# A change to a kernel

A Trainium2 kernel in raw Bass. Each change is traced through the code before it is run; then its result is given, and at the end why.

## The inputs

From the reference program:

~~~python
kernel_name = 'mk_adaln_ffn_d2_seqx_r8_5d5998'
~~~

The reference program's inputs, by name, type and shape:

~~~text
x: float32 [64, 32, 512]
itok_B_8_3872: int32 [64]
itok_B_2_6: int32 [64]
L0_cond_log_dt: float32 [32]
L0_cond_C: float32 [32, 64, 2]
L0_cond_log_A_real: float32 [32, 64]
L0_cond_A_imag: float32 [32, 64]
L0_cond_D: float32 [32]
L0_ffn_weight: float32 [512, 512]
L0_ffn_lora_A: float32 [8, 512, 16]
L0_ffn_lora_B: float32 [8, 16, 512]
L0_ffn_gw1: float32 [32, 512]
L0_ffn_gb1: float32 [32]
L0_ffn_ln_gamma: float32 [32]
L0_ffn_ln_beta: float32 [32]
L0_ffn_gw2: float32 [8, 32]
L0_ffn_gb2: float32 [8]
L1_cond_W_gate: float32 [1376, 512]
L1_cond_W_up: float32 [1376, 512]
L1_cond_W_down: float32 [512, 1376]
L1_cond_A_gate: float32 [1, 16, 16, 512]
L1_cond_B_gate: float32 [1, 16, 1376, 16]
L1_cond_A_up: float32 [1, 16, 16, 512]
L1_cond_B_up: float32 [1, 16, 1376, 16]
L1_cond_A_down: float32 [1, 16, 16, 1376]
L1_cond_B_down: float32 [1, 16, 512, 16]
L1_ffn_gate_w: float32 [16, 512]
L1_ffn_w_gate_up: float32 [16, 256, 512]
L1_ffn_w_down: float32 [16, 512, 128]
L1_ffn_shared_w_gate_up: float32 [1024, 512]
L1_ffn_shared_w_down: float32 [512, 512]
~~~

## The kernel

This version passes the check below. Parts that the changes do not touch are left out, as marked.

~~~python
import concourse.bass as bass
from concourse import mybir
from contextlib import ExitStack
F32 = mybir.dt.float32
F32R = mybir.dt.float32r
I32 = mybir.dt.int32
U32 = mybir.dt.uint32
ALU = mybir.AluOpType
ACT = mybir.ActivationFunctionType
AX_X = mybir.AxisListType.X
P = 128
B, H, D = 64, 32, 512
N = B * H
DC = D // P
NS = 64
RL, QL = 32, D // 32
NT, TW = N // 512, 512
NJ = N // P
BT = TW // H
E0, R0, G0 = 8, 16, 32
# ... lines 21 to 25 left out
E1, I1, S1 = 16, 128, 512
SC = S1 // P
NB = -(-((2 * N + E1 * (P - 1)) // P) // 4) * 4
# ... lines 29 to 38 left out
MAGIC = 12582912.0
# ... lines 40 to 42 left out
def conditioned_blocks(nc, x_heads, s4_par, s4_d, lens, adapters, w0, gw1, gb1_d, lng_d, lnb_d,
                       gw2, gb2_d, w_la, w_st, w_bd, w_sh, gw_d, w_eg, w_ed, out):
    ctx = ExitStack()
    with ctx:
        def sem(name):
            return ctx.enter_context(nc.semaphore(name))
        base = -(-nc.sbuf_base // 32) * 32
        ctx.enter_context(nc.sbuf_tensor("arena", [P, 206 * 256], F32))
        def at(name, kb, cols, dt=F32):
            return nc.alloc_sbuf_tensor_at(name, [P, cols], dt, offset=base + int(kb * 1024))
        bank = [ctx.enter_context(nc.psum_tensor(f"bank{i}", [P, 512], F32)) for i in range(8)]
        ident = at("ident", 0, P)
        ones = at("ones", 0.5, P)
        before = at("before", 1, P)
# ... lines 57 to 59 left out
        slot_u = at("slot_u", 3.25, 2 * NJ, U32)
        gate1 = at("gate1", 3.375, 2 * NJ)
        blk_e = at("blk_e", 3.5, NB, I32)
        tok_id = at("tok_id", 3.75, NJ, U32)
        slot_tok = at("slot_tok", 3.875, NB, U32)
        gwT = at("gwT", 4.25, DC * E1)
        gw1T = at("gw1T", 4.5, DC * G0)
        gb1 = at("gb1", 5, G0)
        lng = at("lng", 5.125, G0)
        lnb = at("lnb", 5.25, G0)
        gb2 = at("gb2", 5.375, E0)
# ... lines 71 to 78 stand in the diff
        y_lo = at("y_lo", 80, DC * TW, F32R)
        toep = at("toep", 88, 2 * CH * D)
# ... lines 81 to 86 left out
        kx = at("kx", 147, 2 * H, I32)
        len_i = at("len_i", 147.25, B, I32)
        ad_i = at("ad_i", 147.5, B, I32)
# ... lines 90 to 93 left out
        a_int = at("a_int", 148.375, AC, I32)
# ... lines 95 to 106 left out
        d_pad = at("d_pad", 185, H * RL)
        d_row = at("d_row", 189, H)
        fine_t = at("fine_t", 190.25, FW)
        zeros = at("zeros", 189.25, P)
        phase = at("phase", 189.75, 2)
        hh = at("hh", 140, NJ * G0)
        hq = at("hq", 142, NJ * G0)
        hT = at("hT", 144, 4 * P)
        rs = at("rs", 146, 8 * NJ)
        ga = at("ga", 146.5, NJ * E0)
        mv = at("mv", 147, NJ * 8)
        mi = at("mi", 147.5, NJ * 8, U32)
        i2 = at("i2", 148, 2 * NJ)
        oh = at("oh", 148.125, 2 * NJ * E0)
        wk = at("wk", 149.125, 2 * NJ * E0)
        cn = at("cn", 150.125, 2 * E0)
        w_te = at("w_te", 150.25, NJ * E0)
        w_exp = at("w_exp", 190, NJ * E0 * R0)
        wT = at("wT", 152, N)
# ... lines 126 to 130 left out
        x1T = at("x1T", 174, NT * DC * TW)
        cT = at("cT", 8, NT * DC * TW)
# ... lines 133 to 152 left out
        sw_hi = at("sw_hi", 70, 2 * SH_W, F32R)
        sw_lo = at("sw_lo", 82, 2 * SH_W, F32R)
        sw_raw = at("sw_raw", 94, 2 * SH_W)
        eg = at("eg", 106, E1 * DC * 2 * I1)
        ed = at("ed", 170, E1 * D)
        lgt = at("lgt", 170, NJ * E1)
        mv1 = at("mv1", 171, NJ * 8)
        mi1 = at("mi1", 171.5, NJ * 8, U32)
        j2 = at("j2", 172, 2 * NJ)
        dl = at("dl", 172.125, 2 * NJ)
        oh1 = at("oh1", 172.5, 2 * NJ * E1)
        ohs = at("ohs", 174.5, NJ * E1)
        sc_a = at("sc_a", 175.5, NJ * E1)
        sc_b = at("sc_b", 176.5, NJ * E1)
        pos1 = at("pos1", 177.5, NJ * E1)
# ... lines 168 to 174 stand in the diff
        c_tok = at("c_tok", 190, 4 * D)
        xg = at("xg", 40, 4 * D)
# ... lines 177 to 185 left out
        x1_dram = nc.dram_tensor("x1_dram", (N, D), F32, kind="Internal").ap()
        c_dram = nc.dram_tensor("c_dram", (N, D), F32, kind="Internal").ap()
        y_dram = nc.dram_tensor("y_dram", (NB * P, D), F32, kind="Internal").ap()
        st_dram = nc.dram_tensor("st_dram", (NB * P, 1), U32, kind="Internal").ap()
# ... lines 190 to 227 left out
        const_done = sem("const_done")
        conv_done = sem("conv_done")
        conv_free = sem("conv_free")
        w0_split = sem("w0_split")
        w0_hi_done = sem("w0_hi_done")
        h_ready = sem("h_ready")
        var_done = sem("var_done")
        sqrt_done = sem("sqrt_done")
        h_norm = sem("h_norm")
        hT_ready = sem("hT_ready")
# ... lines 238 to 243 left out
        w_ready = sem("w_ready")
        wexp_done = sem("wexp_done")
# ... lines 246 to 276 left out
        acthi_done = sem("acthi_done")
        act_split = sem("act_split")
        td_ready = sem("td_ready")
        c_ready = sem("c_ready")
        c_evac = sem("c_evac")
        lgt_ready = sem("lgt_ready")
        ctok_ready = sem("ctok_ready")
# ... lines 284 to 292 stand in the diff
        sw_hi_done = sem("sw_hi_done")
        sw_split = sem("sw_split")
# ... lines 295 to 325 left out
        def over_lags(col, n):
# ... lines 327 to 332 stand in the diff
                   sup_ready: 1, ssilu_done: 1, sprod_done: 1, base_done: 4, sw_split: 4,
# ... lines 334 to 337 left out
        def _(sp):
# ... lines 339 to 342 left out
            sp.dma_start(gw1T[:, :], gw1).then_inc(small_in, 16)
            sp.dma_start(gwT[:, :], gw_d).then_inc(small_in, 16)
# ... lines 345 to 349 left out
            for i in range(4):
                sp.dma_start(gw2bd[G0 * i:G0 * (i + 1), E0 * i:E0 * (i + 1)], gw2).then_inc(small_in, 16)
            sp.dma_start(kpad[:, D:KPW], zeros[0:H, :]).then_inc(kpad_out, 16)
            sp.dma_start(st_dram.rearrange("(p b) o -> p (b o)", p=P), zeros[:, 0:NB].bitcast(U32)).then_inc(list_zero, 16)
# ... lines 354 to 363 left out
            sp.wait_ge(wT_evac, NT)
            sp.dma_start(la_raw[:, :], w_la).then_inc(la_in, 16)
            sp.dma_start(bd_raw[:, :], w_bd).then_inc(bd_in, 16)
            sp.wait_ge(x1_ready, 4 * NT)
# ... lines 368 to 372 left out
            sp.wait_ge(st_used, NT * FC + 2)
            with sp.Fori(0, NT // 2) as it:
                for s in range(2 * SC):
# ... lines 376 to 378 left out
                    if s % SC == 2:
                        sp.wait_ge(csplit, it * 2 * DC + (s // SC + 1) * DC)
                        sp.dma_start(cT[:, bass.ds((it * 2 + s // SC) * (DC * TW), DC * TW)]
# ... lines 382 to 384 left out
            with sp.Fori(0, NB // 4) as it:
# ... lines 386 to 394 left out
        def _(pool):
# ... lines 396 to 400 left out
            def link(ins):
# ... lines 402 to 407 stand in the diff
            g.iota(a_int[:, :], pattern=[[P, AC]], base=0, channel_multiplier=1).then_inc(iota_done, 1)
# ... lines 409 to 415 left out
            link(g.affine_select(out=d_row[0:QL, :], in_=d_row[0:QL, :], compare_op=ALU.is_ge, fill=0.0, base=1 - QL,
# ... lines 417 to 425 left out
            link(g.memset(ident[:, :], 0.0))
            link(g.affine_select(out=ident[:, :], in_=ident[:, :], compare_op=ALU.not_equal, fill=1.0, base=0,
# ... lines 428 to 431 left out
            link(g.iota(e_iota[:, :], pattern=[[1, E1]], base=0, channel_multiplier=0, **allow))
# ... lines 433 to 450 stand in the diff
            for q in c_out:
# ... lines 452 to 455 left out
            for b in range(NB):
                if b >= 4:
                    pool.wait_ge(xgT_ready, b - 3)
                g.indirect_dma_start(out=xg[:, (b % 4) * D:(b % 4 + 1) * D], out_offset=None, in_=c_dram,
                                     in_offset=bass.IndirectOffsetOnAxis(slot_tok[:, b:b + 1], 0),
                                     bounds_check=N - 1).then_inc(xg_in[b % 4], 16)
            for q in y_out:
                pool.wait_ge(q, 16 * (NB // 4 + 1))
            for j in range(NJ):
# ... lines 465 to 467 left out
                g.indirect_dma_start(out=y1[:, u * D:(u + 1) * D], out_offset=None, in_=y_dram,
                                     in_offset=bass.IndirectOffsetOnAxis(slot_u[:, j:j + 1], 0),
                                     bounds_check=NB * P - 1).then_inc(y1_in[u], 16)
                if j >= 4:
                    pool.wait_ge(fma2_done, j - 3)
                g.indirect_dma_start(out=y2[:, u * D:(u + 1) * D], out_offset=None, in_=y_dram,
                                     in_offset=bass.IndirectOffsetOnAxis(slot_u[:, NJ + j:NJ + j + 1], 0),
                                     bounds_check=NB * P - 1).then_inc(y2_in[u], 16)
        @block.scalar
        def _(act):
# ... lines 478 to 482 left out
            a.activation(smv(TANH), smv(AR), ACT.Tanh, scale=0.5).then_inc(tanh_done, 1)
            act.wait_ge(ang_ready, 1)
            a.activation(sn[:, :], ang[:, :], ACT.Sin).then_inc(sin_done, 1)
            a.activation(sh[:, :], ang[:, FW:AW], ACT.Sin, scale=0.5).then_inc(sin_done, 1)
# ... lines 487 to 489 left out
            a.copy(w0_hi[:, :], w0_raw[:, :]).then_inc(w0_hi_done, 1)
            def split_y(t):
                act.wait_ge(y_used, t + 1)
                for c in range(DC):
                    a.copy(y_hi[:, c * TW:(c + 1) * TW], yT[:, bass.ds(t * TW + c * N, TW)]).then_inc(yhi_done, 1)
            act.wait_ge(conv_free, 2 * NG + 4)
            split_y(0)
            act.wait_ge(var_done, 1)
# ... lines 498 to 503 stand in the diff
            def finish_tile(t):
                act.wait_ge(tf_done, t + 2)
                a.copy(t_hi[:, :], t_f[:, :]).then_inc(thi_done, 1)
                if t is not NT - 1:
                    split_y(t + 1)
                else:
                    act.wait_ge(la_in, 16)
                    a.copy(la_hi[:, :], la_raw[:, :]).then_inc(la_hi_done, 1)
                    act.wait_ge(bd_in, 16)
                    a.copy(bd_hi[:, :], bd_raw[:, :]).then_inc(bd_hi_done, 1)
                for m in range(DC):
                    act.wait_ge(x1t_done, t * 4 + (m + 5))
                    a.copy(x1T[:, bass.ds(t * (DC * TW) + m * TW, TW)], x1_t[:, m * TW:(m + 1) * TW]).then_inc(x1t_copied, 1)
                for s in range(4):
                    act.wait_ge(x1tok_ready, t * 4 + (s + 2))
                    act.wait_ge(x1_out[s], t * 16 + 16)
                    a.copy(x1_tok[:, s * D:(s + 1) * D], bank[s % 2][:, :]).then_inc(x1tok_evac, 1)
                    act.wait_ge(x1tok_evac, t * 4 + (s + 3))
                    act.dma_start(x1_dram[bass.ds(t * TW + s * P, P), :], x1_tok[:, s * D:(s + 1) * D]).then_inc(x1_out[s], 16)
            with act.Fori(0, NT - 1) as t:
                finish_tile(t)
            finish_tile(NT - 1)
            def down_lora_hi(it, u):
                for q in range(AC):
                    act.wait_ge(taf_done, it * (2 * LQ) + (LQ * u + 2 * AC + q + 1))
                    a.copy(td_hi[:, q * TW:(q + 1) * TW], ta_f[:, :]).then_inc(tahi_done, 1)
            def evac_c(it, u):
                for m in range(DC):
                    act.wait_ge(c_ready, it * (2 * DC) + (u * DC + m + 1))
                    a.copy(cT[:, bass.ds((it * 2 + u) * (DC * TW) + m * TW, TW)], bank[m][:, :]).then_inc(c_evac, 1)
            def split_x(t):
                for c in range(DC):
                    a.copy(x_hi[:, c * TW:(c + 1) * TW], x1T[:, bass.ds(t * (DC * TW) + c * TW, TW)]).then_inc(xhi_done, 1)
            def hi_gate_up(it, s):
# ... lines 538 to 540 left out
                a.copy(st_hi[:, b * ST_W:b * ST_W + GU], st_raw[:, b * ST_W:b * ST_W + GU]).then_inc(st_hi_done, 1)
            with act.Fori(0, NT // 2) as it:
                for u in range(2):
# ... lines 544 to 551 left out
                    for q in range(2 * AC):
                        act.wait_ge(taf_done, it * (2 * LQ) + (LQ * u + q + 1))
                        a.copy(ta_hi[:, q * TW:(q + 1) * TW], ta_f[:, :]).then_inc(tahi_done, 1)
                    for f in range(FC):
# ... lines 556 to 558 left out
                        a.copy(st_hi[:, b * ST_W + GU:(b + 1) * ST_W],
# ... lines 560 to 566 left out
                        a.copy(act_hi[:, b * TW:(b + 1) * TW], prod_s[:, :]).then_inc(acthi_done, 1)
                down_lora_hi(it, 1)
# ... lines 569 to 582 stand in the diff
                act.wait_ge(sup_ready, it * (2 * SC) + max(s, 1))
                a.copy(sw_hi[:, b * SH_W:b * SH_W + SGU], sw_raw[:, b * SH_W:b * SH_W + SGU]).then_inc(sw_hi_done, 1)
            with act.Fori(0, NT // 2) as it:
                shared_hi_gate_up(it, 0)
                for u in range(2):
                    t = it * 2 + u
                    act.wait_ge(sup_ready, it * (2 * SC) + (u * SC + 1))
                    for c in range(DC):
                        a.copy(x_hi[:, c * TW:(c + 1) * TW], cT[:, bass.ds(t * (DC * TW) + c * TW, TW)]).then_inc(chi_done, 1)
                    for i in range(SC):
# ... lines 593 to 597 left out
                        a.copy(sw_hi[:, b * SH_W + SGU:(b + 1) * SH_W],
# ... lines 599 to 602 left out
                        a.copy(act_hi[:, b * TW:(b + 1) * TW], prod_s[:, :]).then_inc(sacthi_done, 1)
            def evac_x(b4, u, k):
                act.wait_ge(xgT_ready, b4 + (u + 1))
                a.copy(xgT[:, (u % 4) * D:(u % 4 + 1) * D], bank[u % 2][:, :]).then_inc(xgT_evac, 1)
# ... lines 607 to 622 left out
        def _(dve):
            v = nc.vector
            count = [0]
            def link(ins):
                count[0] += 1
                ins.then_inc(dve_step, 1)
                dve.wait_ge(dve_step, count[0])
# ... lines 630 to 707 left out
            link(v.tensor_scalar(a_int[:, :], a_int[:, :], 4, None, ALU.logical_shift_right))
# ... lines 709 to 717 left out
            v.tensor_tensor(w0_lo[:, :], w0_raw[:, :], w0_hi[:, :].bitcast(F32), ALU.subtract).then_inc(w0_split, 1)
            mask_h = mask_len[:, :].rearrange("p (m b) -> p m b", m=DC).unsqueeze(1).broadcast_to([P, 2, DC, B])
            y_heads = yT[:, :].rearrange("p (m b h) -> p h m b", m=DC, b=B)
# ... lines 721 to 727 left out
            def split_y(t):
                for c in range(DC):
                    cs = slice(c * TW, (c + 1) * TW)
                    dve.wait_ge(yhi_done, t * DC + (c + 1))
# ... lines 732 to 743 stand in the diff
            link(v.tensor_reduce(rsv(MU), h3(hh[:, :]), AX_X, ALU.add))
            link(v.tensor_scalar(rsv(MU), rsv(MU), 1.0 / G0, None, ALU.mult))
            link(v.tensor_tensor(h3(hh[:, :]), h3(hh[:, :]), over_k(rsv(MU), G0), ALU.subtract))
            link(v.tensor_tensor(hq[:, :], hh[:, :], hh[:, :], ALU.mult))
            link(v.tensor_reduce(rsv(VAR), h3(hq[:, :]), AX_X, ALU.add))
            v.tensor_scalar(rsv(VAR), rsv(VAR), 1.0 / G0, 1e-5, ALU.mult, ALU.add).then_inc(var_done, 1)
# ... lines 750 to 755 left out
            link(v.tensor_tensor(h3(hh[:, :]), h3(hh[:, :]), over_k(rsv(RC), G0), ALU.mult))
            link(v.tensor_tensor(h3(hh[:, :]), h3(hh[:, :]), over_j(lng[:, :]), ALU.mult))
            link(v.tensor_tensor(h3(hh[:, :]), h3(hh[:, :]), over_j(lnb[:, :]), ALU.add))
# ... lines 759 to 762 left out
            link(v.tensor_tensor(h3(ga[:, :]), h3(bank[2][:, 0:NJ * E0]), over_j(gb2[:, :]), ALU.add))
            for j in range(NJ):
                last = v.max(mv[:, 8 * j:8 * j + 8], ga[:, E0 * j:E0 * j + E0])
            link(last)
            for j in range(NJ):
                last = v.max_index(mi[:, 8 * j:8 * j + 8], mv[:, 8 * j:8 * j + 8], ga[:, E0 * j:E0 * j + E0])
# ... lines 769 to 772 left out
            v.tensor_tensor(rsv(DL), mv3[:, 0, :], mv3[:, 1, :], ALU.subtract).then_inc(dl_ready, 1)
            v.tensor_tensor(oh[:, :].rearrange("p (x e) -> p x e", e=E0),
                            i2[:, :].unsqueeze(2).broadcast_to([P, 2 * NJ, E0]),
                            e_iota[:, 0:E0].unsqueeze(1).broadcast_to([P, 2 * NJ, E0]), ALU.is_equal).then_inc(oh_ready, 1)
# ... lines 777 to 780 left out
            link(v.tensor_tensor(wk[:, :].rearrange("p (x e) -> p x e", e=E0), oh[:, :].rearrange("p (x e) -> p x e", e=E0),
                                 i2[:, :].unsqueeze(2).broadcast_to([P, 2 * NJ, E0]), ALU.mult))
            dve.wait_ge(cnt_ready, 1)
            link(v.tensor_reduce(cn[:, :].rearrange("p (k e) -> p k e", k=2),
                                 bank[2][:, NJ * E0:3 * NJ * E0].rearrange("p (k j e) -> p k e j", k=2, j=NJ), AX_X, ALU.add))
            link(v.tensor_scalar(cn[:, :], cn[:, :], float(CAP0), 1.0 / R0, ALU.is_le, ALU.mult))
            for k in range(2):
# ... lines 788 to 793 stand in the diff
                v.tensor_tensor(t_f[:, :], bank[3][:, :], wT[:, bass.ds(t * TW, TW)], ALU.mult).then_inc(tf_done, 1)
                dve.wait_ge(thi_done, t + 1)
                v.tensor_tensor(t_lo[:, :], t_f[:, :], t_hi[:, :].bitcast(F32), ALU.subtract).then_inc(tsplit, 1)
                if t is not NT - 1:
                    split_y(t + 1)
                else:
                    dve.wait_ge(la_hi_done, 1)
                    v.tensor_tensor(la_lo[:, :], la_raw[:, :], la_hi[:, :].bitcast(F32), ALU.subtract).then_inc(la_split, 1)
                    dve.wait_ge(bd_hi_done, 1)
                    v.tensor_tensor(bd_lo[:, :], bd_raw[:, :], bd_hi[:, :].bitcast(F32), ALU.subtract).then_inc(bd_split, 1)
                dve.wait_ge(x1tok_ready, t * 4 + 1)
                for m in range(DC):
                    dve.wait_ge(x1_ready, t * DC + (m + 1))
                    dve.wait_ge(x1t_copied, t * DC + (m + 1))
                    v.tensor_tensor(x1_t[:, m * TW:(m + 1) * TW].rearrange("p (b g h) -> p b g h", g=NG, h=CH),
                                    bank[4 + m][:, :].rearrange("p (b g h) -> p b g h", g=NG, h=CH),
                                    xh[:, :, m, :, bass.ds(t * BT, BT)].rearrange("p g h b -> p b g h"),
                                    ALU.add).then_inc(x1t_done, 1)
            dve.wait_ge(wT_evac, NT)
            with dve.Fori(0, NT - 1) as t:
                finish_tile(t)
            finish_tile(NT - 1)
            def mask_lora(it, u, q, src):
                m = mask_ad[:, bass.ds(it * (2 * BT) + ((q % AC) * B + u * BT), BT)]
                v.tensor_tensor(ta_f[:, :].rearrange("p (b h) -> p b h", b=BT), src[:, :].rearrange("p (b h) -> p b h", b=BT),
                                m.unsqueeze(2).broadcast_to([P, BT, H]), ALU.mult).then_inc(taf_done, 1)
            def lora_lo(it, u, q, dst, hi_part):
                dve.wait_ge(tahi_done, it * (2 * LQ) + (LQ * u + q + 1))
                v.tensor_tensor(dst, ta_f[:, :], hi_part.bitcast(F32), ALU.subtract).then_inc(ta_split, 1)
# ... lines 823 to 828 left out
            def lo_part(it, s, part, w):
# ... lines 830 to 833 left out
                v.tensor_tensor(st_lo[:, sl], st_raw[:, sl], st_hi[:, sl].bitcast(F32), ALU.subtract).then_inc(st_split, 1)
            TA_BANK = [bank[4], bank[5], bank[0], bank[1]]
            with dve.Fori(0, NT // 2) as it:
                for u in range(2):
                    t = it * 2 + u
                    for c in range(DC):
                        cs = slice(c * TW, (c + 1) * TW)
                        dve.wait_ge(xhi_done, t * DC + (c + 1))
                        v.tensor_tensor(x_lo[:, cs], x1T[:, bass.ds(t * (DC * TW) + c * TW, TW)], x_hi[:, cs].bitcast(F32),
                                        ALU.subtract).then_inc(xsplit, 1)
                    if u == 0:
                        for q in x1_out:
                            dve.wait_ge(q, 16 * NT + 16)
# ... lines 847 to 853 left out
                    for f in range(FC):
# ... lines 855 to 863 left out
                        v.tensor_tensor(act_lo[:, b * TW:(b + 1) * TW], prod_s[:, :], act_hi[:, b * TW:(b + 1) * TW].bitcast(F32),
                                        ALU.subtract).then_inc(act_split, 1)
                        dve.wait_ge(act_split, it * (2 * FC) + (s + 1))
                down_lora(it, 1)
            dve.wait_ge(lgt_ready, 1)
            link(v.tensor_copy(lgt[:, :], bank[6][:, 0:NJ * E1]))
            for j in range(NJ):
                last = v.max(mv1[:, 8 * j:8 * j + 8], lgt[:, E1 * j:E1 * j + E1])
            link(last)
            for j in range(NJ):
                last = v.max_index(mi1[:, 8 * j:8 * j + 8], mv1[:, 8 * j:8 * j + 8], lgt[:, E1 * j:E1 * j + E1])
# ... lines 875 to 877 left out
            link(v.tensor_tensor(oh1[:, :].rearrange("p (x e) -> p x e", e=E1),
                                 j2[:, :].unsqueeze(2).broadcast_to([P, 2 * NJ, E1]),
                                 e_iota[:, :].unsqueeze(1).broadcast_to([P, 2 * NJ, E1]), ALU.is_equal))
# ... lines 881 to 929 stand in the diff
                dve.wait_ge(sw_hi_done, it * (4 * SC) + (2 * s + part + 1))
                v.tensor_tensor(sw_lo[:, sl], sw_raw[:, sl], sw_hi[:, sl].bitcast(F32), ALU.subtract).then_inc(sw_split, 1)
            def shared_base(it, u, r):
# ... lines 933 to 935 left out
                row = cT[:, bass.ds(j * D + r * D, D)]
                v.tensor_tensor(row, bank[r][:, :], row, ALU.add).then_inc(base_done, 1)
            with dve.Fori(0, NT // 2) as it:
                shared_lo(it, 0, 0)
                for u in range(2):
                    t = it * 2 + u
                    for c in range(DC):
                        cs = slice(c * TW, (c + 1) * TW)
                        dve.wait_ge(chi_done, t * DC + (c + 1))
                        v.tensor_tensor(x_lo[:, cs], cT[:, bass.ds(t * (DC * TW) + c * TW, TW)], x_hi[:, cs].bitcast(F32),
                                        ALU.subtract).then_inc(csplit, 1)
# ... lines 947 to 949 left out
                    for i in range(SC):
# ... lines 951 to 959 left out
                        v.tensor_tensor(act_lo[:, b * TW:(b + 1) * TW], prod_s[:, :], act_hi[:, b * TW:(b + 1) * TW].bitcast(F32),
                                        ALU.subtract).then_inc(sact_split, 1)
# ... lines 962 to 984 left out
            for j in range(NJ):
# ... lines 986 to 990 left out
                v.scalar_tensor_tensor(out=fin[:, us], in0=y1[:, us], scalar=gate1[:, j:j + 1],
                                       in1=cT[:, j * D:(j + 1) * D], op0=ALU.mult, op1=ALU.add).then_inc(fma1_done, 1)
# ... lines 993 to 997 left out
        def _(pe):
            mm = nc.tensor.matmul
            def split3(o, w_hi, w_lo, x_hi_, x_lo_, start, stop):
                mm(o, w_hi, x_hi_, start=start, stop=False)
                mm(o, w_hi, x_lo_, start=False, stop=False)
                return mm(o, w_lo, x_hi_, start=False, stop=stop)
            pe.wait_ge(table_done, 2)
            for h in range(H):
                i, c = h // (H // 2), (h % (H // 2)) * RL
                last = mm(bank[i][0:QL, c:c + RL], coarse[:, h * QL:(h + 1) * QL], fine_t[:, h * RL:(h + 1) * RL],
# ... lines 1008 to 1013 left out
            with pe.Fori(0, NG // 2) as it:
                for u in range(2):
                    pe.wait_ge(toep_in[u], it * 16 + 16)
                    for pr in range(2):
                        pe.wait_ge(conv_free, it * 4 + (2 * u + pr + 1))
                        for h2 in range(2):
                            hh_ = 2 * pr + h2
                            for d in range(DC):
                                i0 = (u * CH + hh_) * D + D - P * (d + 1)
                                last = mm(bank[2 * u + pr][:, h2 * DC * B + d * B:(h2 + 1) * DC * B],
                                          toep[:, i0:i0 + P], x5[:, bass.ds(it * 2 + u, 1), 0:DC - d, hh_, :],
                                          start=(d == 0), stop=(d == DC - 1), skip_group_check=True)
                        last.then_inc(conv_done, 1)
            pe.wait_ge(conv_free, 2 * NG + 4)
            pe.wait_ge(small_in, 16 * SMALL_LOADS)
            for j in range(NJ):
                for m in range(DC):
                    last = mm(bank[0][:, G0 * j:G0 * (j + 1)], yT[:, m * N + j * P:m * N + (j + 1) * P],
                              gw1T[:, m * G0:(m + 1) * G0], start=(m == 0), stop=(m == DC - 1))
            last.then_inc(h_ready, 1)
# ... lines 1034 to 1040 stand in the diff
                    pe.wait_ge(ysplit, t * DC + (c + 1))
# ... lines 1042 to 1047 stand in the diff
                        cs = slice(c * TW, (c + 1) * TW)
# ... lines 1049 to 1059 stand in the diff
                    for m in range(DC):
                        last = nc.tensor.transpose(bank[s % 2][:, m * P:(m + 1) * P],
# ... lines 1062 to 1068 stand in the diff
                last = nc.tensor.transpose(bank[1][:, i * P:(i + 1) * P], hh[:, i * P:(i + 1) * P], ident[:, :])
            last.then_inc(hT_ready, 1)
            pe.wait_ge(hT_evac, 1)
            for i in range(4):
                last = mm(bank[2][:, 4 * E0 * i:4 * E0 * (i + 1)], hT[:, i * P:(i + 1) * P], gw2bd[:, :], start=True, stop=True)
# ... lines 1074 to 1080 stand in the diff
                last = nc.tensor.transpose(bank[(j // 4) % 3][:, (j % 4) * P:(j % 4 + 1) * P],
                                           w_exp[:, j * P:(j + 1) * P], ident[:, :])
                if j % 4 == 3:
# ... lines 1084 to 1092 stand in the diff
                t = it * 2 + u
                for q in range(2 * AC):
                    if q >= 2:
                        pe.wait_ge(c_evac, t * DC + (q - 1))
# ... lines 1097 to 1104 left out
            def gate_or_up(it, s, which):
                b = s % 2
                u = s // FC
                for c in range(DC + AC):
                    w0c = b * ST_W + which * GA_W + c * P
# ... lines 1110 to 1113 left out
                    else:
                        q = which * AC + c - DC
# ... lines 1116 to 1121 left out
            def down(it, s):
# ... lines 1123 to 1133 left out
                for m in range(DC):
                    if f == 0 and m >= 2:
                        pe.wait_ge(c_evac, (it * 2 + u) * DC + (m + 1))
# ... lines 1137 to 1140 left out
            with pe.Fori(0, NT // 2) as it:
# ... lines 1142 to 1160 left out
                            last = split3(bank[m][:, :], bd_hi[:, bs], bd_lo[:, bs], td_hi[:, ts], td_lo[:, ts], False, q == AC - 1)
                        last.then_inc(c_ready, 1)
            def c_at(j, m):
                o = (j // 4) * DC * TW + m * TW + (j % 4) * P
                return cT[:, o:o + P]
            pe.wait_ge(c_evac, NT * DC + 4)
            for j in range(NJ):
                for m in range(DC):
                    last = mm(bank[6][:, E1 * j:E1 * (j + 1)], c_at(j, m), gwT[:, m * E1:(m + 1) * E1],
                              start=(m == 0), stop=(m == DC - 1))
            last.then_inc(lgt_ready, 1)
            for j in range(NJ):
                if j >= 6:
                    pe.wait_ge(ctok_evac, j - 5)
                for m in range(DC):
                    last = nc.tensor.transpose(bank[j % 6][:, m * P:(m + 1) * P], c_at(j, m), ident[:, :])
                last.then_inc(ctok_ready, 1)
            pe.wait_ge(ohs_ready, 1)
            mm(bank[7][:, 0:NJ * E1], before[:, :], ohs[:, :], start=True, stop=True).then_inc(pos_ready, 1)
            mm(bank[7][:, NJ * E1:2 * NJ * E1], ones[:, :], ohs[:, :], start=True, stop=True).then_inc(pos_ready, 1)
            pe.wait_ge(ctok_evac, NJ)
            def shared_down(it, s):
# ... lines 1183 to 1187 left out
                for r in range(4):
# ... lines 1189 to 1191 left out
                    mm(bank[r][:, :], act_hi[:, xs], sw_hi[:, ws], start=(i == 0), stop=False)
                    mm(bank[r][:, :], act_hi[:, xs], sw_lo[:, ws], start=False, stop=False)
                    last = mm(bank[r][:, :], act_lo[:, xs], sw_hi[:, ws], start=False, stop=(i == SC - 1))
                    if i == SC - 1:
                        last.then_inc(base_ready, 1)
            with pe.Fori(0, NT // 2) as it:
# ... lines 1198 to 1218 left out
            pe.wait_ge(blk_ready, 1)
# ... lines 1220 to 1237 left out
            def turn_h(b4, u):
# ... lines 1239 to 1241 left out
                nc.tensor.transpose(bank[4][:, 0:P], eh[:, q * I1:(q + 1) * I1], ident[:, :]).then_inc(ehT_ready, 1)
# ... lines 1243 to 1323 left out
~~~

## The check

Each version is built for the chip and then run in the instruction-level simulator with its race detector on. The run must end, and the outputs must be finite and agree with the reference within bounds. A version can fail by a data race, a semaphore race, a deadlock, NaN or inf, wrong values, a read of memory that it has not written, or a refusal by the build. The simulator fills memory that was never written with NaN and refuses most reads of bytes that still belong to an earlier tile.

## Change 1, to the kernel above

~~~diff
--- before.py
+++ after.py
@@ -71,8 +71,7 @@
         gw2bd = at("gw2bd", 5.5, 4 * E0)
         b_iota = at("b_iota", 5.75, NB)
         list_u = at("list_u", 6, 2 * NJ, U32)
-        slot_b = at("slot_b", 6.125, 2 * NJ, U32)
-        slot_bf = at("slot_bf", 6.25, 2 * NJ)
+        slot_b = at("slot_b", 6.125, 2 * NJ)
         xT = at("xT", 8, NG * DC * CH * B)
         yT = at("yT", 40, DC * N)
         y_hi = at("y_hi", 72, DC * TW, F32R)
@@ -168,7 +167,6 @@
         tot1 = at("tot1", 178.5, NJ * E1)
         ohp = at("ohp", 179.5, 2 * NJ * E1)
         nbk = at("nbk", 181.5, 8 * E1)
-        nbi = at("nbi", 182, E1, I32)
         bcmp = at("bcmp", 182.25, NB * E1)
         ebf = at("ebf", 185.5, NB)
         slf = at("slf", 185.75, 2 * NJ)
@@ -284,9 +282,9 @@
         ctok_evac = sem("ctok_evac")
         ohs_ready = sem("ohs_ready")
         pos_ready = sem("pos_ready")
+        pos_evac = sem("pos_evac")
         dl1_ready = sem("dl1_ready")
         th1_ready = sem("th1_ready")
-        slots_ready = sem("slots_ready")
         blk_ready = sem("blk_ready")
         chi_done = sem("chi_done")
         csplit = sem("csplit")
@@ -327,6 +325,16 @@
             return col.unsqueeze(2).broadcast_to([P, H, n])
         def over_heads(col):
             return col.unsqueeze(1).broadcast_to([P, H, col.shape[1]])
+        def h3(tile):
+            return tile.rearrange("p (j k) -> p j k", j=NJ)
+        def over_k(col, k):
+            return col.unsqueeze(2).broadcast_to([P, NJ, k])
+        def over_j(row):
+            return row.unsqueeze(1).broadcast_to([P, NJ, row.shape[1]])
+        def repeat_weights(copy, half):
+            n = NJ * E0 // 2
+            return copy(w_exp[:, half * n * R0:(half + 1) * n * R0].rearrange("p (j r) -> p j r", r=R0),
+                        w_te[:, half * n:(half + 1) * n].unsqueeze(2).broadcast_to([P, n, R0]))
         GU, SGU = 2 * GA_W, 2 * DC * P
         CREDITS = {conv_free: 4, conv_done: 4, y_used: 1, tf_done: 1, x1t_done: 4, x1t_copied: 4, x1tok_ready: 1,
                    x1tok_evac: 2, up_ready: 1, silu_done: 1, prod_done: 1, c_evac: 4, st_split: 4, st_used: 2,
@@ -402,6 +410,12 @@
                 count[0] += 1
                 ins.then_inc(pool_step, 1)
                 pool.wait_ge(pool_step, count[0])
+            def fold(t, total):
+                w = E1 // 2
+                while w > 1:
+                    link(g.tensor_tensor(t[:, :, 0:w], t[:, :, 0:w], t[:, :, w:2 * w], ALU.add))
+                    w //= 2
+                link(g.tensor_tensor(total, t[:, :, 0], t[:, :, 1], ALU.add))
             g.iota(r_iota[:, :], pattern=[[-1, RL]], base=RL - 1, channel_multiplier=0, **allow).then_inc(iota_done, 1)
             g.iota(q_iota[:, :], pattern=[[-RL, QL]], base=RL * (QL - 1), channel_multiplier=0, **allow).then_inc(iota_done, 1)
             g.iota(l_iota[:, :], pattern=[[P, DC]], base=P - 1, channel_multiplier=-1, **allow).then_inc(iota_done, 1)
@@ -433,18 +447,58 @@
             link(g.iota(b_iota[:, :], pattern=[[1, NB]], base=0, channel_multiplier=0, **allow))
             link(g.iota(tok_id[:, :], pattern=[[P, NJ]], base=0, channel_multiplier=1))
             pool.sem_inc(const_done, 1)
-            pool.wait_ge(w_ready, 1)
-            g.tensor_copy(w_exp[:, :].rearrange("p (j r) -> p j r", r=R0),
-                          w_te[:, :].unsqueeze(2).broadcast_to([P, NJ * E0, R0])).then_inc(wexp_done, 1)
             pool.wait_ge(c_ready, 4 * NT)
             g.dma_start(eg[:, :], w_eg).then_inc(eg_in, 16)
-            pool.wait_ge(slots_ready, 1)
+            pool.wait_ge(pos_evac, 2)
+            src, dst = tot1, sc_a
+            for d in (1, 2, 4, 8):
+                w = d * E1
+                g.tensor_copy(dst[:, 0:w], src[:, 0:w])
+                link(g.tensor_tensor(dst[:, w:], src[:, w:], src[:, 0:NJ * E1 - w], ALU.add))
+                src, dst = dst, (sc_b if dst is sc_a else sc_a)
+            incl = src
+            link(g.tensor_tensor(pos1[:, :], pos1[:, :], incl[:, :], ALU.add))
+            link(g.tensor_tensor(pos1[:, :], pos1[:, :], tot1[:, :], ALU.subtract))
+            cntv = incl[:, (NJ - 1) * E1:NJ * E1]
+            nb = [nbk[:, i * E1:(i + 1) * E1] for i in range(8)]
+            link(g.tensor_scalar(nb[0], cntv, (P - 1) / 2, 1.0 / P, ALU.add, ALU.mult))
+            link(g.tensor_scalar(nb[0], nb[0], MAGIC, None, ALU.add))
+            link(g.tensor_scalar(nb[0], nb[0], -MAGIC, None, ALU.add))
+            si = 0
+            for i, d in enumerate((1, 2, 4, 8)):
+                g.tensor_copy(nb[i + 1][:, 0:d], nb[si][:, 0:d])
+                link(g.tensor_tensor(nb[i + 1][:, d:], nb[si][:, d:], nb[si][:, 0:E1 - d], ALU.add))
+                si = i + 1
+            link(g.tensor_tensor(nb[5], nb[4], nb[0], ALU.subtract))
+            link(g.tensor_scalar(nb[5], nb[5], float(P), None, ALU.mult))
+            link(g.tensor_tensor(h3(pos1[:, :]), h3(pos1[:, :]), over_j(nb[5]), ALU.add))
+            for k in range(2):
+                link(g.tensor_tensor(ohp[:, k * NJ * E1:(k + 1) * NJ * E1], oh1[:, k * NJ * E1:(k + 1) * NJ * E1],
+                                     pos1[:, :], ALU.mult))
+            fold(ohp[:, :].rearrange("p (x e) -> p x e", e=E1), slf[:, :])
+            link(g.tensor_copy(slot_u[:, :], slf[:, :]))
+            link(g.tensor_scalar(slot_b[:, :], slf[:, :], -(P - 1) / 2, 1.0 / P, ALU.add, ALU.mult))
+            link(g.tensor_scalar(slot_b[:, :], slot_b[:, :], MAGIC, None, ALU.add))
+            link(g.tensor_scalar(slot_b[:, :], slot_b[:, :], -MAGIC, -float(P * NB - 1), ALU.add, ALU.mult))
+            link(g.tensor_scalar(slf[:, :], slf[:, :], float(NB), None, ALU.mult))
+            link(g.tensor_tensor(slf[:, :], slf[:, :], slot_b[:, :], ALU.add))
+            link(g.tensor_copy(list_u[:, :], slf[:, :]))
             pool.wait_ge(list_zero, 16)
             for k in range(2):
                 for j in range(NJ):
                     g.indirect_dma_start(out=st_dram, out_offset=bass.IndirectOffsetOnAxis(list_u[:, k * NJ + j:k * NJ + j + 1], 0),
                                          in_=tok_id[:, j:j + 1], in_offset=None,
                                          bounds_check=NB * P - 1).then_inc(list_out, 16)
+            link(g.tensor_tensor(bcmp[:, :].rearrange("p (b e) -> p b e", e=E1),
+                                 b_iota[:, :].unsqueeze(2).broadcast_to([P, NB, E1]),
+                                 nb[4].unsqueeze(1).broadcast_to([P, NB, E1]), ALU.subtract))
+            link(g.tensor_scalar(bcmp[:, :], bcmp[:, :], 1.0, 0.0, ALU.add, ALU.max))
+            link(g.tensor_scalar(bcmp[:, :], bcmp[:, :], 1.0, None, ALU.min))
+            fold(bcmp[:, :].rearrange("p (b e) -> p b e", e=E1), ebf[:, :])
+            link(g.tensor_scalar(blk_e[:, :], ebf[:, :], float(E1 - 1), None, ALU.min))
+            pool.wait_ge(th1_ready, 1)
+            link(g.tensor_scalar(gate1[:, 0:NJ], dl[:, NJ:2 * NJ], 0.5, 0.5, ALU.mult, ALU.add))
+            g.tensor_scalar(gate1[:, NJ:2 * NJ], dl[:, NJ:2 * NJ], -0.5, 0.5, ALU.mult, ALU.add).then_inc(blk_ready, 1)
             pool.wait_ge(list_out, 32 * NJ)
             g.dma_start(slot_tok[:, :], st_dram.rearrange("(p b) o -> p (b o)", p=P)).then_inc(list_in, 16)
             pool.wait_ge(blk_ready, 1)
@@ -498,6 +552,8 @@
             a.activation(rsv(SD), rsv(VAR), ACT.Sqrt).then_inc(sqrt_done, 1)
             act.wait_ge(dl_ready, 1)
             a.activation(rsv(TH), rsv(DL), ACT.Tanh, scale=0.5).then_inc(th_ready, 1)
+            act.wait_ge(w_ready, 1)
+            repeat_weights(a.copy, 1).then_inc(wexp_done, 1)
             for i in range(NT):
                 act.wait_ge(wT_ready, i + 1)
                 a.copy(wT[:, i * TW:(i + 1) * TW], bank[i % 3][:, :]).then_inc(wT_evac, 1)
@@ -569,14 +625,18 @@
                 evac_c(it, 1)
             for j in range(NJ):
                 u = j % 4
+                if j == 9:
+                    act.wait_ge(dl1_ready, 1)
+                    a.activation(dl[:, NJ:2 * NJ], dl[:, 0:NJ], ACT.Tanh, scale=0.5).then_inc(th1_ready, 1)
                 act.wait_ge(ctok_ready, j + 1)
                 if j >= 4:
                     act.wait_ge(c_out[u], 16 * (j // 4))
                 a.copy(c_tok[:, u * D:(u + 1) * D], bank[j % 6][:, :]).then_inc(ctok_evac, 1)
                 act.wait_ge(ctok_evac, j + 1)
                 act.dma_start(c_dram[j * P:(j + 1) * P, :], c_tok[:, u * D:(u + 1) * D]).then_inc(c_out[u], 16)
-            act.wait_ge(dl1_ready, 1)
-            a.activation(dl[:, NJ:2 * NJ], dl[:, 0:NJ], ACT.Tanh, scale=0.5).then_inc(th1_ready, 1)
+            for which, dst in ((0, pos1), (1, tot1)):
+                act.wait_ge(pos_ready, which + 1)
+                a.copy(dst[:, :], bank[7][:, which * NJ * E1:(which + 1) * NJ * E1]).then_inc(pos_evac, 1)
             def shared_hi_gate_up(it, s):
                 b = s % 2
                 act.wait_ge(sw_in[b], it * (16 * SC) + 16 * (s // 2 + 1))
@@ -732,12 +792,6 @@
                     v.tensor_tensor(y_lo[:, cs], yT[:, bass.ds(t * TW + c * N, TW)], y_hi[:, cs].bitcast(F32),
                                     ALU.subtract).then_inc(ysplit, 1)
             split_y(0)
-            def h3(tile):
-                return tile.rearrange("p (j k) -> p j k", j=NJ)
-            def over_k(col, k):
-                return col.unsqueeze(2).broadcast_to([P, NJ, k])
-            def over_j(row):
-                return row.unsqueeze(1).broadcast_to([P, NJ, row.shape[1]])
             dve.wait_ge(small_in, 16 * SMALL_LOADS)
             dve.wait_ge(h_ready, 1)
             link(v.tensor_tensor(h3(hh[:, :]), h3(bank[0][:, :]), over_j(gb1[:, :]), ALU.add))
@@ -788,6 +842,8 @@
                 wk_k = h3(wk[:, k * NJ * E0:(k + 1) * NJ * E0])
                 link(v.tensor_tensor(wk_k, wk_k, over_j(cn[:, k * E0:(k + 1) * E0]), ALU.mult))
             v.tensor_tensor(w_te[:, :], wk[:, 0:NJ * E0], wk[:, NJ * E0:2 * NJ * E0], ALU.add).then_inc(w_ready, 1)
+            dve.wait_ge(w_ready, 1)
+            repeat_weights(v.tensor_copy, 0).then_inc(wexp_done, 1)
             xh = xT[:, :].rearrange("p (g c h b) -> p g c h b", g=NG, c=DC, h=CH)
             def finish_tile(t):
                 dve.wait_ge(t_ready, t + 1)
@@ -881,49 +937,6 @@
             v.tensor_tensor(ohs[:, :], oh1[:, 0:NJ * E1], oh1[:, NJ * E1:2 * NJ * E1], ALU.add).then_inc(ohs_ready, 1)
             mv4 = mv1[:, :].rearrange("p (j k) -> p k j", k=8)
             v.tensor_tensor(dl[:, 0:NJ], mv4[:, 0, :], mv4[:, 1, :], ALU.subtract).then_inc(dl1_ready, 1)
-            dve.wait_ge(pos_ready, 2)
-            v.tensor_copy(pos1[:, :], bank[7][:, 0:NJ * E1])
-            link(v.tensor_copy(tot1[:, :], bank[7][:, NJ * E1:2 * NJ * E1]))
-            src, dst = tot1, sc_a
-            for d in (1, 2, 4, 8):
-                w = d * E1
-                v.tensor_copy(dst[:, 0:w], src[:, 0:w])
-                link(v.tensor_tensor(dst[:, w:], src[:, w:], src[:, 0:NJ * E1 - w], ALU.add))
-                src, dst = dst, (sc_b if dst is sc_a else sc_a)
-            incl = src
-            link(v.tensor_tensor(pos1[:, :], pos1[:, :], incl[:, :], ALU.add))
-            link(v.tensor_tensor(pos1[:, :], pos1[:, :], tot1[:, :], ALU.subtract))
-            cntv = incl[:, (NJ - 1) * E1:NJ * E1]
-            link(v.tensor_scalar(nbi[:, :], cntv, float(P - 1), None, ALU.add))
-            link(v.tensor_scalar(nbi[:, :], nbi[:, :], 7, None, ALU.logical_shift_right))
-            nb = [nbk[:, i * E1:(i + 1) * E1] for i in range(8)]
-            link(v.tensor_copy(nb[0], nbi[:, :]))
-            si = 0
-            for i, d in enumerate((1, 2, 4, 8)):
-                v.tensor_copy(nb[i + 1][:, 0:d], nb[si][:, 0:d])
-                link(v.tensor_tensor(nb[i + 1][:, d:], nb[si][:, d:], nb[si][:, 0:E1 - d], ALU.add))
-                si = i + 1
-            link(v.tensor_tensor(nb[5], nb[4], nb[0], ALU.subtract))
-            link(v.tensor_scalar(nb[5], nb[5], float(P), None, ALU.mult))
-            link(v.tensor_tensor(h3(pos1[:, :]), h3(pos1[:, :]), over_j(nb[5]), ALU.add))
-            for k in range(2):
-                link(v.tensor_tensor(ohp[:, k * NJ * E1:(k + 1) * NJ * E1], oh1[:, k * NJ * E1:(k + 1) * NJ * E1],
-                                     pos1[:, :], ALU.mult))
-            link(v.tensor_reduce(slf[:, :], ohp[:, :].rearrange("p (x e) -> p x e", e=E1), AX_X, ALU.add))
-            link(v.tensor_copy(slot_u[:, :], slf[:, :]))
-            link(v.tensor_scalar(slot_b[:, :], slot_u[:, :], 7, None, ALU.logical_shift_right))
-            link(v.tensor_copy(slot_bf[:, :], slot_b[:, :]))
-            link(v.tensor_scalar(slf[:, :], slf[:, :], float(NB), None, ALU.mult))
-            v.scalar_tensor_tensor(out=list_u[:, :], in0=slot_bf[:, :], scalar=-float(P * NB - 1), in1=slf[:, :],
-                                   op0=ALU.mult, op1=ALU.add).then_inc(slots_ready, 1)
-            link(v.tensor_tensor(bcmp[:, :].rearrange("p (b e) -> p b e", e=E1),
-                                 b_iota[:, :].unsqueeze(2).broadcast_to([P, NB, E1]),
-                                 nb[4].unsqueeze(1).broadcast_to([P, NB, E1]), ALU.is_ge))
-            link(v.tensor_reduce(ebf[:, :], bcmp[:, :].rearrange("p (b e) -> p b e", e=E1), AX_X, ALU.add))
-            link(v.tensor_scalar(blk_e[:, :], ebf[:, :], float(E1 - 1), None, ALU.min))
-            dve.wait_ge(th1_ready, 1)
-            v.tensor_scalar(gate1[:, 0:NJ], dl[:, NJ:2 * NJ], 0.5, 0.5, ALU.mult, ALU.add)
-            v.tensor_scalar(gate1[:, NJ:2 * NJ], dl[:, NJ:2 * NJ], -0.5, 0.5, ALU.mult, ALU.add).then_inc(blk_ready, 1)
             def shared_lo(it, s, part):
                 b = s % 2
                 sl = slice(b * SH_W, b * SH_W + SGU) if part == 0 else slice(b * SH_W + SGU, (b + 1) * SH_W)
@@ -1034,7 +1047,7 @@
             def w0m(part, c, m):
                 return part[:, c * D + m * P:c * D + (m + 1) * P]
             A0, B0 = DC * D, DC * D + DC * P
-            def start_tile(t):
+            def lora_a0(t):
                 pe.wait_ge(tf_done, t + 1)
                 for c in range(DC):
                     cs = slice(c * TW, (c + 1) * TW)
@@ -1042,6 +1055,7 @@
                     last = split3(bank[3][:, :], w0_hi[:, A0 + c * P:A0 + (c + 1) * P], w0_lo[:, A0 + c * P:A0 + (c + 1) * P],
                                   y_hi[:, cs], y_lo[:, cs], c == 0, c == DC - 1)
                 last.then_inc(t_ready, 1)
+            def main_product(t):
                 for m in range(DC):
                     pe.wait_ge(x1t_done, t * DC + (m + 1))
                     for c in range(DC):
@@ -1049,11 +1063,12 @@
                         last = split3(bank[4 + m][:, :], w0m(w0_hi, c, m), w0m(w0_lo, c, m), y_hi[:, cs], y_lo[:, cs],
                                       c == 0, False)
                 last.then_inc(y_used, 1)
-            def finish_tile(t):
+            def lora_b0(t):
                 pe.wait_ge(tsplit, t + 1)
                 for m in range(DC):
                     split3(bank[4 + m][:, :], w0_hi[:, B0 + m * P:B0 + (m + 1) * P], w0_lo[:, B0 + m * P:B0 + (m + 1) * P],
                            t_hi[:, :], t_lo[:, :], False, True).then_inc(x1_ready, 1)
+            def turn_x1(t):
                 pe.wait_ge(x1t_done, t * DC + (DC + 4))
                 for s in range(4):
                     pe.wait_ge(x1tok_evac, t * 4 + (s + 1))
@@ -1062,7 +1077,8 @@
                                                    x1_t[:, m * TW + s * P:m * TW + (s + 1) * P], ident[:, :])
                     last.then_inc(x1tok_ready, 1)
             pe.wait_ge(w0_split, 1)
-            start_tile(0)
+            lora_a0(0)
+            main_product(0)
             pe.wait_ge(const_done, 4)
             pe.wait_ge(h_norm, 1)
             for i in range(4):
@@ -1074,7 +1090,7 @@
             last.then_inc(g_ready, 1)
             pe.wait_ge(oh_ready, 1)
             mm(bank[2][:, NJ * E0:3 * NJ * E0], ones[:, :], oh[:, :], start=True, stop=True).then_inc(cnt_ready, 1)
-            pe.wait_ge(wexp_done, 1)
+            pe.wait_ge(wexp_done, 2)
             for j in range(NJ):
                 if j == 12:
                     pe.wait_ge(wT_evac, 1)
@@ -1084,9 +1100,12 @@
                     last.then_inc(wT_ready, 1)
             pe.wait_ge(wT_evac, NT)
             with pe.Fori(0, NT - 1) as t:
-                finish_tile(t)
-                start_tile(t + 1)
-            finish_tile(NT - 1)
+                lora_b0(t)
+                lora_a0(t + 1)
+                turn_x1(t)
+                main_product(t + 1)
+            lora_b0(NT - 1)
+            turn_x1(NT - 1)
             pe.wait_ge(la_split, 1)
             pe.wait_ge(x1tok_evac, 4 * NT + 2)
             def lora_a(it, u):
~~~

### Trace

1. Hunks in order.
- `slot_b` becomes F32, and `slot_bf` and `nbi` go.
- `pos_evac` is added and `slots_ready` removed.
- `h3`, `over_k`, `over_j` and `repeat_weights` move to the shared scope.
- Pool gains `fold` and the slot, list, block and gate arithmetic (`pos1`, `tot1`, `sc_a`, `sc_b`, `nbk`, `ohp`, `slf`, `bcmp`, `ebf`, `gate1`), and loses the `w_exp` copy.
- ACT writes half 1 of `w_exp`, takes the tanh at j == 9, and copies bank 7 into `pos1` and `tot1`.
- DVE writes half 0 of `w_exp` and loses the slot block.
- PE splits `start_tile`/`finish_tile` into four functions and waits `wexp_done` for 2.

2. `w_exp`. NJ*E0 is 128, so n = 64 and each half is 64*16 = 1024 columns: 0:1024 on DVE, 1024:2048 on ACT. The sources are `w_te` 0:64 and 64:128, both behind `w_ready`. Each writer adds one to `wexp_done`, and PE's `wait_ge(wexp_done, 2)` can only be met by both. `x1T` spans 174 to 206 KiB over `w_exp`, but its first write comes after ACT's own `wT` copies, which need `wT_ready`. This closes.

3. PE loop, t = 0. `lora_b0(0)` waits `tsplit` 1. `lora_a0(1)` waits `tf_done` 2, which is the credit of 1 plus DVE's first, so bank 3 has been read. It also waits `ysplit`. ACT's `split_y(1)` waits `y_used` 2, which is the credit plus `main_product(0)`. Nothing there depends on `turn_x1(0)`. `turn_x1(0)` waits `x1t_done` 8 = 4 + 4; DVE reaches that after `split_y(1)` without needing `t_ready` 2. `main_product(1)` waits 5..8, also met. No cycle.

4. Does the earlier `t_ready` let tile 1 overwrite something still in use? `t_hi` and `t_lo` are rewritten only after DVE's second `tf_done`, which needs `lora_a0(1)`, behind `lora_b0(0)` in PE order. The skill's TensorE page has matmuls completing in program order. `x1_t` is rewritten after `wait_ge(x1tok_ready, t * 4 + 1)`: at t = 1 that is 5 = credit + 4 turns. At t = 2 it is 9, and the final tile (t = 3) needs 13 = 1 + 12. The tail calls `lora_b0(3)` and `turn_x1(3)`. This closes.

5. Pool arithmetic. For `nb[0]`, count 0 gives 63.5/128 = 0.496, rounded to 0; 1 gives 0.504, to 1; 128 gives 1.496, to 1; 129 gives 1.504, to 2. That is the ceiling, with no ties. For `slot_b`, slot 127 gives 0.496, to 0, and 128 gives 0.504, to 1. NB: (4096 + 2032)/128 = 47, rounded up to 48. Then slot 128b+p gives 48(128b+p) - 6143b = 48p + b, as the list layout wants, and every intermediate is below 2^24.

6. `fold` takes w = 8, 4, 2, then adds columns 0 and 1, so all 16 entries enter. `slf` is 32 columns and `ebf` 48, matching. `bcmp`: b - end + 1 clamped to 0..1 is 1 exactly when b >= end. The prefix scan ends in `sc_b` after four swaps, with `tot1` intact for the subtraction. The gates are 0.5 ± 0.5·tanh as before.

7. Pool operands are all SBUF; bank 7 is read by ACT, so the rule against Pool touching PSUM holds. The unlinked `g.tensor_copy(dst[:, 0:w], ...)` precedes a linked add. Each core keeps its own partitions and its own order, and no operand crosses partitions, so the add's completion covers the copy.

8. Aliases. `pos1` and `tot1` lie in `x1T`. ACT writes them after `pos_ready`, behind `ohs_ready` from DVE, behind all `x1T` use. `ed` (170 to 202 KiB) covers all the scratch from 170 KiB up. Its load is in left-out lines; Pool's `blk_ready` is raised after its last scratch use. DVE now reads a `gate1` written by Pool. The final loop's waits are left out, but the `y1` gathers come later on the Pool queue, behind `pool.wait_ge(blk_ready, 1)`.

9. ACT at j == 9 waits `dl1_ready`. DVE reaches it from `lgt_ready`, which PE raises before any `c_tok` transpose, so there is no cycle. PE at j = 15 needs `ctok_evac` 10, which ACT supplies after the tanh.

10. Bank 7. PE issues
`mm(bank[7][:, 0:NJ * E1], ...).then_inc(pos_ready, 1)` and then
`mm(bank[7][:, NJ * E1:2 * NJ * E1], ...).then_inc(pos_ready, 1)`, columns 0:256 and 256:512 of one 2 KiB bank. The removed DVE code waited for 2. ACT now does `act.wait_ge(pos_ready, which + 1)`, which is 1 for `which` = 0, then reads bank 7. Is the second matmul ordered against that read? It waits on nothing from ACT, and ACT's wait is met by the first matmul alone. The intervening ACT waits (`ctok_ready` 16, `ctok_evac`) concern earlier PE work and ACT's own copies. Nothing orders them. The skill's PSUM page says a TensorE write and a ScalarE read in one bank and quadrant collide even at disjoint columns, and that guarding must be by bank. Both span all 128 partitions.

11. Would they overlap in time? PE can reach both matmuls once `ctok_evac` is 10 and the transposes end; ACT may still have several `c_tok` copies to do. On that likely schedule the second matmul is over before ACT reads. The bytes are disjoint, so the values would be right. Only a check by bank and by declared order would see it.

12. Any reuse of bank 7 afterwards: PE waits only `ctok_evac` NJ, before ACT's copies. The shared phase needs `chi_done` and `sw_hi_done`, which come after them on ACT's queue, so later products are ordered.

13. Weighing. Arithmetic, tile reordering, `w_exp` halves and aliases hold. The sole fault is ACT's first read of bank 7 behind `pos_ready` 1 while PE's second matmul into that bank is unordered. It is a bank conflict in program order though probably not in time. The forecast is a race report on bank 7, with real room for a pass if the check compares bytes or actual times.

Verdict before the run: it fails with a data race (chance of passing: 46 in 100).

### Result

The version failed with a data race.

~~~text
PsumBankConflict: PSUM bank conflict (core 0): Activation READ(bank7) and the earlier PE WRITE(bank7) both use PSUM bank 7, partitions 0-31, and nothing orders them: the earlier instruction is PE instruction #3395 and engine Activation is only synchronized with PE instructions through #3394.
Prior Instruction I-5911 :  PE Matmult out=[dt.float32@bank7_set+256:[[512, 128], [1, 256]]] in=[dt.float32@ohs_157_set:[[256, 128], [1, 256]], dt.float32@ones_50_set:[[128, 128], [1, 128]]] start_tensor_calc=True stop_tensor_calc=True tile_size=(128, 128) tile_position=(0, 0)  update:S[pos_ready]++1
Current Instruction I-1839 : ACT TensorCopy wait:S[pos_ready]>=1 out=[dt.float32@pos1_160_set:[[256, 128], [1, 256]]] in=[dt.float32@bank7_set:[[512, 128], [1, 256]]]  update:S[pos_evac]++1
~~~

## Trying a fix

Step 10 of the trace found this fault. PE instruction #3395 is the second matmul, into bank7 columns 256 on; Activation's copy into `pos1` waits only for `pos_ready` at 1, which covers #3394. The repair tried here holds the first copy until `pos_ready` is 2.

~~~diff
--- before.py
+++ after.py
@@ -635,6 +635,6 @@
                 act.wait_ge(ctok_evac, j + 1)
                 act.dma_start(c_dram[j * P:(j + 1) * P, :], c_tok[:, u * D:(u + 1) * D]).then_inc(c_out[u], 16)
+            act.wait_ge(pos_ready, 2)
             for which, dst in ((0, pos1), (1, tot1)):
-                act.wait_ge(pos_ready, which + 1)
                 a.copy(dst[:, :], bank[7][:, which * NJ * E1:(which + 1) * NJ * E1]).then_inc(pos_evac, 1)
             def shared_hi_gate_up(it, s):
~~~

Both matmuls now finish before either copy reads bank 7, and both raise `pos_ready` without waiting for those copies, so no cycle arises. `pos_evac` still reaches 2. The semaphore is raised twice in all, so the count is exact. What remains is a second fault hidden behind the first, chiefly in the new Pool arithmetic or its scratch reuse, whose loads and waits are partly left out. Chance of passing: 77 in 100.

The patched version passed the check.

The run confirms that the race report on bank 7 is gone and the check passes; the patched version was not run on a chip. The wait cures the fault: it is the count that the removed DVE code waited for. It gives up only an overlap of ACT's first copy with the second matmul, which was the hazard itself. PE could instead hold its second matmul until `pos_evac` is 1, with ACT's waits left at `which + 1`; that was not run.

## Why change 1 failed

The deciding rule is the Trainium skill's on PSUM: two engines must be kept apart by bank and quadrant, not by address. It measured TensorE writes against ScalarE reads colliding even at disjoint columns, with an error status and mostly wrong data read. Before the change, DVE's `dve.wait_ge(pos_ready, 2)` stood ahead of both copies. A run on the chip can go wrong if the two overlap in time. Whether they do was not run.

The trace in hindsight. The forecast was right. Step 10 decided it, with the correct pair, columns and wait value. Step 1 is wrong on one helper: `repeat_weights` is new in the diff and does not move.

Step 11 is false where it reasons "The bytes are disjoint, so the values would be right": the Trainium skill's PSUM page has colliding readers mostly getting wrong data even at disjoint columns. Its "likely schedule" is a guess at timing. It also leaves out PE's `pe.wait_ge(ohs_ready, 1)`. A late `ohs_ready` would not by itself bring ACT to `pos_ready` first, since ACT waits at j == 9 for `dl1_ready`, which DVE raises after `ohs_ready`; but no wait makes ACT's first read follow the second matmul.

The result settles step 13's doubt: for two engines in one PSUM bank and quadrant, the check goes by bank and declared order, not by bytes. The pass of the patched version agrees with step 13 that this was the sole fault that the check sees. Steps 8 and 12 rest partly on left-out lines, for the `ed` load, the final loop and PE's later waits.

To carry over. When a change moves the reading of a PSUM bank to another engine and splits one wait into a wait per part, check that every matmul into that bank, in a quadrant that is read, is ordered before or after each read, whatever columns each one writes.
